# A change to a kernel

A Trainium2 kernel in Tile for eight cores. Each change is traced through the code before it is run; then its result is given, and at the end why.

## The inputs

From the reference program:

~~~python
kernel_name = 'mk_prb_d1_jaxref_r4_564115'
~~~

The reference program's inputs, by name, type and shape, before any split over the cores:

~~~text
L0_attn_x: bfloat16 [8, 1024, 256]
L0_attn_Wq: bfloat16 [256, 256]
L0_attn_bq: bfloat16 [256]
L0_attn_Wk: bfloat16 [256, 256]
L0_attn_bk: bfloat16 [256]
L0_attn_Wv: bfloat16 [256, 256]
L0_attn_bv: bfloat16 [256]
L0_attn_Wo: bfloat16 [256, 256]
L0_attn_bo: bfloat16 [256]
L0_attn_g1: bfloat16 [256]
L0_attn_b1: bfloat16 [256]
L0_attn_W1: bfloat16 [256, 1024]
L0_attn_c1: bfloat16 [1024]
L0_attn_W2: bfloat16 [1024, 256]
L0_attn_c2: bfloat16 [256]
L0_attn_g2: bfloat16 [256]
L0_attn_b2: bfloat16 [256]
L0_ffn_gate_w: bfloat16 [8, 256]
L0_ffn_expert_w: bfloat16 [8, 256, 256]
~~~

## The kernel

This version passes the check below.

~~~python
import ml_dtypes
import numpy as np
from concourse import bass, mybir
from concourse.libnrt import (
    PhysicalAddress,
    get_dma_mask_from_physical,
    logical_to_physical_core_id,
)
BF = mybir.dt.bfloat16
F32 = mybir.dt.float32
I32 = mybir.dt.int32
U32 = mybir.dt.uint32
ALU = mybir.AluOpType
ACTF = mybir.ActivationFunctionType
AX = mybir.AxisListType
S, D, H, HD, FFN, E, NT = 1024, 256, 16, 16, 1024, 8, 8
WIN = 160
PAD = 64
EPS = 1e-5
RANGE = 60
PRO = (64, 0)
def input_shard_spec():
    return {"L0_attn_x": (("core_a", "core_b", "hbm"), None, None)}
def _tables(nc):
    p = np.arange(128)[:, None]
    c = np.arange(32)[None, :]
    first = np.zeros((128, 128), np.float32)
    first[0] = 1.0
    tab = np.concatenate(
        [
            np.eye(128),
            c >= p % 32,
            c <= p % 32,
            first,
            np.broadcast_to(E - np.arange(E), (128, E)),
            (p % 64) // 16 == np.arange(4)[None, :],
            p < np.arange(128)[None, :],
            np.ones((128, 128)),
            np.broadcast_to(128 * np.arange(8), (128, 8)),
            np.broadcast_to(128 * np.tril(np.ones((8, 8)), -1).reshape(-1), (128, 64)),
            np.broadcast_to(np.arange(16), (128, 16)),
        ],
        axis=1,
    )
    return nc.inline_tensor(tab.astype(ml_dtypes.bfloat16), name="tab")
def _band(nc):
    d = np.arange(640)[None, :] - 256 - np.arange(128)[:, None]
    return nc.inline_tensor(np.where(np.abs(d) <= 64, 0.0, -1e30).astype(ml_dtypes.bfloat16), name="band")
def kernel(tc, ins, outs):
    nc = tc.nc
    out = outs[0]
    x = ins["L0_attn_x"]
    V, A, P, PE, SP = nc.vector, nc.scalar, nc.gpsimd, nc.tensor, nc.sync
    from contextlib import ExitStack
    es = ExitStack()
    with es:
        cp = es.enter_context(tc.sbuf_pool(name="const", bufs=1))
        wk = es.enter_context(tc.sbuf_pool(name="work", bufs=3))
        ps_s = es.enter_context(tc.psum_pool(name="ps_s", bufs=2))
        ps_m = es.enter_context(tc.psum_pool(name="ps_m", bufs=2))
        ps_av = es.enter_context(tc.psum_pool(name="ps_av", bufs=2))
        ET = mybir.EngineType
        es_ms = ExitStack()
        es_ms.enter_context(tc.manual_schedule(engines={ET.Pool, ET.SP, ET.PE}))
        def ct(shape, dt, name):
            return cp.tile(shape, dt, name=name)
        def zero(eng, ap):
            eng.memset(ap.bitcast(F32), 0.0)
        xt = ct([128, NT, D], BF, "xt")
        xv = x[:, :, :].rearrange("o (t p) d -> p (o t) d", p=128)
        tab = ct([128, 676], BF, "tabb")
        A.dma_start(out=tab[:], in_=_tables(nc)[:, :])
        for c in range(4):
            SP.dma_start(out=xt[:, 2 * c : 2 * c + 2, :], in_=xv[:, 2 * c : 2 * c + 2, :])
        def load_w(name, kt, n, eng):
            t = ct([128, kt, n], BF, name)
            eng.dma_start(out=t[:], in_=ins[name][:, :].rearrange("(k p) n -> p k n", p=128))
            return t
        ident = tab[:, 0:128]
        tri = tab[:, 128:192].rearrange("p (a c) -> p a c", a=2)
        firstrow = tab[:, 192:320]
        etab = tab[:, 320:328]
        upper = tab[:, 332:460]
        ones = tab[:, 460:588]
        thr = tab[:, 588:596]
        below = tab[:, 596:660].rearrange("p (e f) -> p e f", f=E)
        slot = tab[:, 660:676]
        Wk = load_w("L0_attn_Wk", 2, D, A)
        Wq = load_w("L0_attn_Wq", 2, D, A)
        Wv = load_w("L0_attn_Wv", 2, D, SP)
        def load_pp(name, k):
            t = ct([128, k], BF, name + "_b")
            SP.dma_start(out=t[:], in_=ins[name][:].rearrange("(k p) -> p k", p=128))
            return t
        def load_bc(name):
            t = ct([128, D], BF, name + "_r")
            SP.dma_start(out=t[:], in_=ins[name][:].partition_broadcast(128))
            return t
        def load_row(name):
            t = ct([1, D], BF, name + "_r")
            SP.dma_start(out=t[:], in_=ins[name][:].unsqueeze(0))
            return t
        bqb = load_pp("L0_attn_bq", 2)
        Wo = load_w("L0_attn_Wo", 2, D, SP)
        bvb = load_pp("L0_attn_bv", 2)
        bo = load_row("L0_attn_bo")
        gw = ct([E, D], BF, "gw")
        SP.dma_start(out=gw[:], in_=ins["L0_ffn_gate_w"][:, :])
        ew = ct([128, E, 2, D], BF, "ew")
        ewv = ins["L0_ffn_expert_w"][:, :, :].rearrange("e (f p) h -> p e f h", p=128)
        for c in range(2):
            SP.dma_start(out=ew[:, 4 * c : 4 * c + 4], in_=ewv[:, 4 * c : 4 * c + 4])
        W1 = load_w("L0_attn_W1", 2, FFN, SP)
        b1b = load_pp("L0_attn_b1", 2)
        g1b = load_pp("L0_attn_g1", 2)
        c1b = load_pp("L0_attn_c1", 8)
        c2 = load_row("L0_attn_c2")
        b1r = load_row("L0_attn_b1")
        b2 = load_bc("L0_attn_b2")
        g2 = load_bc("L0_attn_g2")
        W2 = load_w("L0_attn_W2", 8, D, SP)
        kx = ct([128, 2, 2, 16, 4, 32], BF, "kx")
        vs = ct([128, 4, NT, 4, 17], BF, "vs")
        vbdf = [ct([128, 4352], BF, f"vbd{hf}") for hf in range(2)]
        vbd = [v[:].rearrange("p (i s t g d) -> p i s t g d", i=4, s=4, t=4, g=4) for v in vbdf]
        qT = ct([128, 2, S + 2 * PAD], BF, "qT")
        nhalf = ct([128, 8], F32, "nhalf")
        epst = ct([128, 1], F32, "epst")
        sel = ct([128, 4], F32, "sel")
        bq = ct([128, 2], F32, "bq")
        g1 = ct([128, 2], F32, "g1")
        c1 = ct([128, 8], F32, "c1")
        xn = ct([128, NT, D], BF, "xn")
        xnT = ct([128, 2, S], BF, "xnT")
        es_at = ExitStack()
        atp = es_at.enter_context(tc.sbuf_pool(name="attn", bufs=1))
        NPT = 4
        PT = [atp.tile([128, 2, 4, 576], BF, name=f"PT{i}") for i in range(NPT)]
        wz = ct([128, 512], BF, "wz")
        zero(V, wz[:])
        P.memset(epst[:], EPS)
        P.memset(nhalf[:], -0.5)
        dummy = ct([128, 4], F32, "dummy")
        A.activation(dummy[:, 0:1], epst[:], ACTF.Sqrt)
        zero(P, qT[:, :, 0:PAD])
        zero(P, qT[:, :, PAD + S :])
        zero(P, vbdf[0][:])
        P.memset(vs[:, :, :, :, 16:17], 1.0)
        P.tensor_copy(sel[:], tab[:, 328:332])
        zero(P, vbdf[1][:])
        P.tensor_copy(bq[:], bqb[:])
        for t in PT:
            zero(P, t[:, 0, :, 0:64])
            zero(P, t[:, 0, :, 224:352])
            zero(P, t[:, 1, :, 160:288])
            zero(P, t[:, 1, :, 448:512])
        P.tensor_copy(g1[:], g1b[:])
        P.tensor_copy(c1[:], c1b[:])
        cb1 = ct([128, D], BF, "cb1")
        zero(P, cb1[:])
        P.tensor_tensor(out=cb1[0:1, :], in0=c2[:], in1=b1r[:], op=ALU.add)
        NJ = 15
        xs = nc.dram_tensor("xs", [NJ * 128, D], BF)
        ys = nc.dram_tensor("ys", [NJ * 128, D], BF)
        SP.dma_start(out=xs[:, :].rearrange("(j p) d -> p j d", p=128),
                     in_=wz[:, 0:D].unsqueeze(1).to_broadcast([128, NJ, D]))
        wps = ps_av.tile([128, 512], F32, name="av")
        for n in range(26):
            PE.matmul(wps[:], lhsT=wz[:, 0:128], rhs=wz[:], start=True, stop=True)
        mv0 = [wk.tile([128, 2, 2], F32, name=f"mv0{c}") for c in range(4)]
        sds = {}
        def ln0_stats(c):
            for j in range(2):
                st = wk.tile([128, 6], F32, name="st0")
                V.bn_stats(out=st[:], in_=xt[:, 2 * c + j, :])
                V.bn_aggr(out=mv0[c][:, j, :], in_=st[:])
            sds[c] = wk.tile([128, 2], F32, name="sd")
            A.activation(sds[c][:], mv0[c][:, :, 1], ACTF.Sqrt, bias=epst[:])
            if c == 3:
                A.activation(dummy[:, 2:4], sds[c][:], ACTF.Exp, scale=-1.0)
        def ln0_apply(c):
            V.reciprocal(out=mv0[c][:, :, 1], in_=sds[c][:])
            tp = ps_m.tile([128, 2, 256], BF, name="mm")
            for j in range(2):
                t = 2 * c + j
                V.tensor_scalar(
                    out=xn[:, t, :], in0=xt[:, t, :], scalar1=mv0[c][:, j, 0:1], scalar2=mv0[c][:, j, 1:2],
                    op0=ALU.subtract, op1=ALU.mult,
                )
                for k in range(2):
                    PE.transpose(
                        tp[:, k, 128 * j : 128 * j + 128],
                        xn[:, t, 128 * k : 128 * k + 128], ident,
                    )
            A.copy(xnT[:, :, 256 * c : 256 * c + 256], tp[:])
        def proj(hf, pts=(0, 1)):
            cs = slice(512 * hf, 512 * hf + 512)
            for pt in pts:
                pk = ps_s.tile([128, 2, 512], F32, name="s")
                for w, W in enumerate((Wk, Wq)):
                    for k in range(2):
                        PE.matmul(pk[:, w], lhsT=W[:, k, 128 * pt : 128 * pt + 128],
                                  rhs=xnT[:, k, cs], start=k == 0, stop=k == 1)
                kT = wk.tile([128, 16, 32], BF, name="kT")
                A.copy(kT[:].rearrange("p b j -> p (b j)"), pk[:, 0])
                for i in range(4):
                    V.tensor_scalar_mul(kx[:, hf, pt, :, i, :], kT[:], sel[:, i : i + 1])
                qo = qT[:, pt, PAD + 512 * hf : PAD + 512 * hf + 512]
                A.activation(qo, pk[:, 1], ACTF.Identity, bias=bq[:, pt : pt + 1])
        def vproj(t):
            pv = ps_av.tile([128, 4, 4, 16], F32, name="av")
            for k in range(2):
                PE.matmul(pv[:], lhsT=xnT[:, k, 128 * t : 128 * t + 128],
                          rhs=Wv[:, k, :].rearrange("p (g i d) -> p i g d", g=4, i=4),
                          start=k == 0, stop=k == 1)
            if t % 2:
                A.copy(vs[:, :, t, :, 0:16], pv[:])
            else:
                V.tensor_copy(vs[:, :, t, :, 0:16], pv[:])
        vdram = [nc.dram_tensor(f"vdram{hf}", [128, 1088], BF) for hf in range(2)]
        def vspread(hf):
            ts = slice(4 * hf, 4 * hf + 4)
            SP.dma_start(out=vdram[hf].rearrange("p (i t n) -> p i t n", i=4, t=4),
                         in_=vs[:, :, ts].rearrange("p i t g d -> p i t (g d)"))
            for i in range(4):
                SP.dma_start(
                    out=vbd[hf][32 * i : 32 * i + 32, i].rearrange("j s t g d -> j s (t g d)"),
                    in_=vdram[hf].rearrange("(s j) (i n) -> j i s n", s=4, i=4)[:, i])
        gT = ct([128, 2, E], BF, "gT")
        oh = ct([128, NT + 1, E], BF, "oh")
        P.memset(oh[:, NT, :], 0.0)
        posi = ct([128, NT], U32, "posi")
        tei = ct([1, 16], I32, "tei")
        xsb = ct([128, NJ, D], BF, "xsb")
        def gate_transpose():
            gp = ps_m.tile([128, 2, E], BF, name="mm")
            for k in range(2):
                PE.transpose(gp[:, k, :], gw[:, 128 * k : 128 * k + 128], ident[0:E, 0:E])
            A.copy(gT[:], gp[:])
        def gate_scores():
            sc = ps_m.tile([128, NT, E], F32, name="mm")
            for t in range(NT):
                for k in range(2):
                    PE.matmul(sc[:, t, :], lhsT=xnT[:, k, 128 * t : 128 * t + 128], rhs=gT[:, k, :],
                              start=k == 0, stop=k == 1)
            scs = wk.tile([128, NT, E], F32, name="scs")
            V.tensor_copy(scs[:], sc[:])
            mx = wk.tile([128, NT], F32, name="mx")
            V.tensor_reduce(out=mx[:], in_=scs[:], axis=AX.X, op=ALU.max)
            eq = wk.tile([128, NT, E], F32, name="eq")
            eb = etab.unsqueeze(1).to_broadcast([128, NT, E])
            V.tensor_tensor(out=eq[:], in0=scs[:], in1=mx[:].unsqueeze(2).to_broadcast([128, NT, E]), op=ALU.is_ge)
            V.tensor_tensor(out=eq[:], in0=eq[:], in1=eb, op=ALU.mult)
            code = wk.tile([128, NT], F32, name="code")
            V.tensor_reduce(out=code[:], in_=eq[:], axis=AX.X, op=ALU.max)
            V.tensor_tensor(out=oh[:, 0:NT, :], in0=code[:].unsqueeze(2).to_broadcast([128, NT, E]), in1=eb, op=ALU.is_equal)
        def gate_sort():
            rk = ps_m.tile([128, NT + 1, E], F32, name="mm")
            PE.matmul(rk[:], lhsT=upper, rhs=oh[:], start=True, stop=False)
            for t in range(NT):
                PE.matmul(rk[:, t + 1 :, :], lhsT=ones, rhs=oh[:, t : t + 1, :].to_broadcast([128, NT - t, E]),
                          start=False, stop=t == NT - 1)
            rks = wk.tile([128, NT + 1, E], F32, name="rks")
            V.tensor_copy(rks[:], rk[:])
            w = wk.tile([128, 16, E], F32, name="gw0")
            tl = wk.tile([128, E], F32, name="tl")
            V.tensor_tensor(out=w[:, 0:E, :], in0=rks[:, NT, :].unsqueeze(2).to_broadcast([128, E, 8]),
                            in1=thr.unsqueeze(1).to_broadcast([128, E, 8]), op=ALU.is_gt)
            V.tensor_reduce(out=tl[:], in_=w[:, 0:E, :], axis=AX.X, op=ALU.add)
            bs = wk.tile([128, E], F32, name="bs")
            V.tensor_tensor(out=w[:, 0:E, :], in0=below, in1=tl[:].unsqueeze(1).to_broadcast([128, E, E]), op=ALU.mult)
            V.tensor_reduce(out=bs[:], in_=w[:, 0:E, :], axis=AX.X, op=ALU.add)
            po = wk.tile([128, NT, E], F32, name="po")
            V.tensor_tensor(out=po[:], in0=rks[:, 0:NT, :], in1=bs[:].unsqueeze(1).to_broadcast([128, NT, E]), op=ALU.add)
            V.tensor_tensor(out=po[:], in0=po[:], in1=oh[:, 0:NT, :], op=ALU.mult)
            pos = wk.tile([128, NT], F32, name="pos")
            V.tensor_reduce(out=pos[:], in_=po[:], axis=AX.X, op=ALU.add)
            V.tensor_copy(posi[:], pos[:])
            sent = []
            for t in range(NT):
                d = P.indirect_dma_start(
                    out=xs[:, :], out_offset=bass.IndirectOffsetOnAxis(ap=posi[:, t : t + 1], axis=0),
                    in_=xn[:, t, :], in_offset=None)
                for o in sent:
                    tc.declare_no_dep(d.ins, o.ins, reason="distinct rows")
                sent.append(d)
            en = wk.tile([1, E], F32, name="en")
            V.tensor_single_scalar(en[:], bs[0:1, :], 1.0 / 128.0, op=ALU.mult)
            V.tensor_tensor(out=en[:], in0=en[:], in1=tl[0:1, :], op=ALU.add)
            V.tensor_tensor(out=w[0:1], in0=slot[0:1, :].unsqueeze(2).to_broadcast([1, 16, E]),
                            in1=en[:].unsqueeze(1).to_broadcast([1, 16, E]), op=ALU.is_ge)
            te = wk.tile([1, 16], F32, name="te")
            V.tensor_reduce(out=te[:], in_=w[0:1], axis=AX.X, op=ALU.add)
            V.tensor_single_scalar(te[:], te[:], float(E - 1), op=ALU.min)
            V.tensor_copy(tei[:], te[:])
        def load_sorted():
            for h in range(2):
                js = slice(8 * h, min(8 * h + 8, NJ))
                SP.dma_start(out=xsb[:, js, :], in_=xs[:, :].rearrange("(j p) d -> p j d", p=128)[:, js])
        weT = ct([128, E, 2, D], BF, "weT")
        xnb = ct([128, NT, D], BF, "xnb")
        base = ct([128, NT, D], BF, "base")
        c1f = ct([128, 8], F32, "c1f")
        W1g = ct([128, 2, FFN], BF, "W1g")
        dg1 = ct([128, 2, 128], BF, "dg1")
        def fold_wo():
            ro = wk.tile([128, D], BF, name="ro")
            rp = ps_m.tile([128, D], F32, name="mm")
            for k in range(2):
                PE.matmul(rp[:], lhsT=bvb[:, k : k + 1].to_broadcast([128, 128]), rhs=Wo[:, k, :],
                          start=k == 0, stop=False)
            PE.matmul(rp[:], lhsT=firstrow[0:1, :], rhs=bo[:], start=False, stop=True)
            A.copy(ro[:], rp[:])
            V.tensor_tensor(out=xnb[:], in0=xn[:], in1=ro[:].unsqueeze(1).to_broadcast([128, NT, D]), op=ALU.add)
        def fold_w1():
            c1p = ps_m.tile([128, 8], F32, name="mm")
            for f in range(8):
                for k in range(2):
                    PE.matmul(c1p[:, f : f + 1], lhsT=W1[:, k, 128 * f : 128 * f + 128], rhs=b1b[:, k : k + 1],
                              start=k == 0, stop=k == 1)
            V.tensor_tensor(out=c1f[:], in0=c1p[:], in1=c1[:], op=ALU.add)
            for k in range(2):
                V.tensor_scalar_mul(W1g[:, k, :], W1[:, k, :], g1[:, k : k + 1])
                V.tensor_scalar_mul(dg1[:, k, :], ident, g1[:, k : k + 1])
        def we_transpose(e):
            tp = ps_m.tile([128, 2, D], BF, name="mm")
            for k in range(2):
                for f in range(2):
                    PE.transpose(tp[:, k, 128 * f : 128 * f + 128], ew[:, e, f, 128 * k : 128 * k + 128], ident)
            if e % 2:
                A.copy(weT[:, e], tp[:])
            else:
                V.tensor_copy(weT[:, e], tp[:])
        def base_part(c):
            ts = slice(2 * c, 2 * c + 2)
            P.tensor_tensor(out=base[:, ts], in0=xn[:, ts], in1=xt[:, ts], op=ALU.add)
        n1T = ct([128, 2, S], BF, "n1T")
        rec = ct([128, NT, H], F32, "rec")
        obs, ots, us, mvs = {}, {}, {}, {}
        def pwin(tb, pr):
            return PT[tb % NPT][:, pr].rearrange("p g (k c) -> p g k c", c=288)[:, :, :, PRO[pr] : PRO[pr] + WIN]
        def scores(tb, pr, pt):
            v = pwin(tb, pr)
            sp = ps_s.tile([128, 2, 512], F32, name="s")
            for kk in range(2):
                kb = 4 * tb + 2 * pr + kk
                w0 = 32 * kb
                for rr in range(2):
                    PE.matmul(
                        sp[:, rr, WIN * kk : WIN * kk + WIN],
                        lhsT=kx[64 * rr : 64 * rr + 64, kb // 16, pt, kb % 16].rearrange("p i j -> p (i j)"),
                        rhs=qT[64 * rr : 64 * rr + 64, pt, w0 : w0 + WIN],
                        start=True, stop=True,
                    )
            A.activation(v[:, 2 * pt : 2 * pt + 2],
                         sp[:, :, 0 : 2 * WIN].rearrange("p r (k c) -> p r k c", c=WIN),
                         ACTF.Exp, scale=0.25)
        def mask(tb, pr):
            v = pwin(tb, pr)
            for a in range(2):
                (P if a and tb > 3 else V).tensor_tensor(
                    out=v[:, :, :, 128 * a : 128 * a + 32], in0=v[:, :, :, 128 * a : 128 * a + 32],
                    in1=tri[:, a, :].unsqueeze(1).unsqueeze(1).to_broadcast([128, 4, 2, 32]), op=ALU.mult)
        def attend(t, g, av):
            kbs = list(range(max(0, 4 * t - 2), min(31, 4 * t + 5) + 1))
            for n, kb in enumerate(kbs):
                tb, kk = kb // 4, kb % 4
                half = t - (tb - 1 if kk < 2 else tb)
                c0 = 256 * (kk % 2) + 128 * half
                PE.matmul(av[:, g], lhsT=PT[tb % NPT][:, kk // 2, g, c0 : c0 + 128],
                          rhs=vbd[kb // 16][:, :, kb % 4, kb // 4 % 4, g, :], start=n == 0, stop=n == len(kbs) - 1)
        def norm(t, av):
            avv = av[:].rearrange("p g i d -> p (g i) d")
            V.reciprocal(out=rec[:, t, :].unsqueeze(2), in_=avv[:, :, 16:17])
            obs[t] = wk.tile([128, H, HD], BF, name="ob")
            V.tensor_tensor(out=obs[t][:], in0=avv[:, :, 0:16],
                            in1=rec[:, t, :].unsqueeze(2).to_broadcast([128, H, HD]), op=ALU.mult)
        def o_transpose(t):
            tp = ps_m.tile([128, 2, 128], BF, name="mm")
            ob = obs[t][:].rearrange("p h d -> p (h d)")
            for k in range(2):
                PE.transpose(tp[:, k, :], ob[:, 128 * k : 128 * k + 128], ident)
            ots[t] = wk.tile([128, 2, 128], BF, name="OT")
            if t < 5:
                A.copy(ots[t][:], tp[:])
            else:
                V.tensor_copy(ots[t][:], tp[:])
        def o_proj(t):
            pa = ps_m.tile([128, D], F32, name="mm")
            for k in range(2):
                PE.matmul(pa[:], lhsT=ots[t][:, k, :], rhs=Wo[:, k, :], start=k == 0, stop=k == 1)
            us[t] = wk.tile([128, D], F32, name="u")
            V.tensor_tensor(out=us[t][:], in0=pa[:], in1=xnb[:, t, :], op=ALU.add)
            st = wk.tile([128, 6], F32, name="st1")
            mvs[t] = wk.tile([128, 2], F32, name="mv1")
            V.bn_stats(out=st[:], in_=us[t][:])
            V.bn_aggr(out=mvs[t][:], in_=st[:])
            V.tensor_scalar_add(mvs[t][:, 1:2], mvs[t][:, 1:2], EPS)
            P.tensor_tensor(out=mvs[t][:, 1:2], in0=mvs[t][:, 1:2], in1=nhalf[:, 0:1], op=ALU.pow)
        n1s = {}
        def ln1(t):
            n1s[t] = wk.tile([128, D], BF, name="n1")
            V.tensor_scalar(out=n1s[t][:], in0=us[t][:], scalar1=mvs[t][:, 0:1], scalar2=mvs[t][:, 1:2],
                            op0=ALU.subtract, op1=ALU.mult)
        def n1_transpose(t):
            th = ps_m.tile([128, 2, 128], BF, name="mm")
            for k in range(2):
                PE.transpose(th[:, k, :], n1s[t][:, 128 * k : 128 * k + 128], ident)
            if t < 4:
                A.copy(n1T[:, :, 128 * t : 128 * t + 128], th[:])
            else:
                V.tensor_copy(n1T[:, :, 128 * t : 128 * t + 128], th[:])
        ysb = ct([128, NJ, D], BF, "ysb")
        xsTs = {}
        regs = []
        def load_experts():
            _, vals = nc.values_load_multi_w_load_instructions(
                tei[0:1, 0:NJ], engines=[mybir.EngineType.PE], min_val=0, max_val=E - 1,
                skip_runtime_bounds_check_because="clamped to E - 1 above, and a sum of 0/1 flags is not negative")
            regs.extend(vals)
        def job_transpose(p):
            n = min(2, NJ - 2 * p)
            tp = ps_m.tile([128, 2, 2, 128], BF, name="mm")
            for q in range(n):
                for k in range(2):
                    PE.transpose(tp[:, q, k, :], xsb[:, 2 * p + q, 128 * k : 128 * k + 128], ident)
            xsTs[p] = wk.tile([128, 2, 2, 128], BF, name="xsT")
            A.copy(xsTs[p][:, 0:n], tp[:, 0:n])
        def job_matmul(p):
            n = min(2, NJ - 2 * p)
            pm = ps_m.tile([128, 2, D], F32, name="mm")
            for q in range(n):
                for k in range(2):
                    PE.matmul(pm[:, q], lhsT=xsTs[p][:, q, k, :], rhs=weT[:, bass.ds(regs[2 * p + q], 1), k, :],
                              start=k == 0, stop=k == 1)
            V.tensor_tensor(out=ysb[:, 2 * p : 2 * p + n, :], in0=pm[:, 0:n],
                            in1=b2[:].unsqueeze(1).to_broadcast([128, n, D]), op=ALU.add)
            if p in (3, 7):
                js = slice(8 * (p // 4), 2 * p + n)
                SP.dma_start(out=ys[:, :].rearrange("(j p) d -> p j d", p=128)[:, js], in_=ysb[:, js])
        def expert_gather(t):
            P.indirect_dma_start(
                out=base[:, t, :], out_offset=None,
                in_=ys[:, :], in_offset=bass.IndirectOffsetOnAxis(ap=posi[:, t : t + 1], axis=0),
                compute_op=ALU.add)
        ln0_stats(0)
        ln0_stats(1)
        ln0_apply(0)
        ln0_stats(2)
        ln0_apply(1)
        ln0_stats(3)
        ln0_apply(2)
        ln0_apply(3)
        for c in range(4):
            base_part(c)
        gate_transpose()
        for t in range(4):
            vproj(t)
        vspread(0)
        proj(0)
        gate_scores()
        vproj(4)
        scores(0, 0, 0)
        vproj(5)
        vproj(6)
        scores(0, 0, 1)
        mask(0, 0)
        vproj(7)
        vspread(1)
        scores(0, 1, 0)
        gate_sort()
        load_sorted()
        scores(0, 1, 1)
        mask(0, 1)
        proj(1, [0])
        scores(1, 0, 0)
        fold_wo()
        scores(1, 0, 1)
        mask(1, 0)
        proj(1, [1])
        scores(1, 1, 0)
        we_transpose(0)
        scores(1, 1, 1)
        mask(1, 1)
        jobs = list(range(8))
        pend = []
        def job_step():
            if jobs:
                j = jobs.pop(0)
                job_transpose(j)
                pend.append(j)
            if len(pend) > 1 or (pend and not jobs):
                job_matmul(pend.pop(0))
        okc = ct([128, NT], F32, "okc")
        flag = ct([1, 1], I32, "flag")
        def guard_tile(t):
            lo = wk.tile([128, H], F32, name="lo")
            V.tensor_single_scalar(lo[:], rec[:, t, :], 2.0**-RANGE, op=ALU.is_ge)
            V.scalar_tensor_tensor(out=lo[:], in0=rec[:, t, :], scalar=2.0**RANGE, in1=lo[:],
                                   op0=ALU.is_le, op1=ALU.mult)
            V.tensor_reduce(out=okc[:, t : t + 1], in_=lo[:], axis=AX.X, op=ALU.add)
        def guard_flag():
            okb = wk.tile([128, NT], BF, name="okb")
            V.tensor_copy(okb[:], okc[:])
            cnt = ps_m.tile([1, NT], F32, name="mm")
            PE.matmul(cnt[:], lhsT=ones[:, 0:1], rhs=okb[:], start=True, stop=True)
            cs = wk.tile([1, 1], F32, name="cs")
            V.tensor_reduce(out=cs[:], in_=cnt[:], axis=AX.X, op=ALU.add)
            V.tensor_copy(flag[:], cs[:])
        band = _band(nc)
        GT = ct([128, 4, 8, 256], BF, "GT")
        def ffn1(c, f2s=range(4)):
            for f2 in f2s:
                pf = ps_s.tile([128, 2, 512], F32, name="s")
                for w in range(2):
                    f = 2 * f2 + w
                    for k in range(2):
                        PE.matmul(pf[:, w, 0:256], lhsT=W1g[:, k, 128 * f : 128 * f + 128],
                                  rhs=n1T[:, k, 256 * c : 256 * c + 256], start=k == 0, stop=k == 1)
                for w in range(2):
                    f = 2 * f2 + w
                    A.activation(GT[:, c, f, :], pf[:, w, 0:256], ACTF.Gelu_apprx_tanh, bias=c1f[:, f : f + 1])
        def safe_attention(chunks):
            with tc.sbuf_pool(name="safe", bufs=1) as sf:
                ef = ew[:].rearrange("p e f h -> p (e f h)")
                bc = ef[:, 0:768].bitcast(F32)
                u = ef[:, 768:1280].bitcast(F32)
                kc = ef[:, 1280:1664].rearrange("p (c b j) -> p c b j", c=3, b=4)
                qc = ef[:, 1664:1792]
                ob = ef[:, 1792:2048].rearrange("p (g i d) -> p g i d", g=4, i=4)
                oT = ef[:, 2048:2304].rearrange("p (k q) -> p k q", k=2)
                n1 = ef[:, 2304:2560]
                n1c = ef[:, 2560:3072].rearrange("p (k q) -> p k q", k=2)
                w1c = ef[:, 3072:3328].rearrange("p (k q) -> p k q", k=2)
                xf = xsb[:].rearrange("p j d -> p (j d)")
                sc = xf[:, 0:1536].bitcast(F32).rearrange("p (r n) -> p r n", r=2)
                pb = xf[:, 1536:2304].rearrange("p (r n) -> p r n", r=2)
                pT = xf[:, 2304:3072].rearrange("p (r n) -> p r n", r=2)
                bias = xf[:, 3072:3712]
                A.dma_start(out=bias, in_=band[:, :])
                vc = sf.tile([128, 3, 2, 17], BF, name="vc")
                mx = sf.tile([128, 2], F32, name="smx")
                rc = sf.tile([128, 2], F32, name="rc")
                st = sf.tile([128, 6], F32, name="sst")
                mv = sf.tile([128, 2], F32, name="smv")
                def bound(v, hi):
                    return v.with_bounds(min_val=0, max_val=hi)
                with tc.For_i(0, NT, 1) as t:
                    T0 = bound(t - ((t + 7) >> 3) - ((t + 1) >> 3), NT - 3)
                    V.tensor_copy(bc, bias[:, bass.ds(bound((T0 - t) * 128 + 256, 256), 384)])
                    with tc.For_i(0, 8, 1) as n:
                        pt, i = bound(n >> 2, 1), bound(n % 4, 3)
                        V.tensor_copy(qc, qT[:, bass.ds(pt, 1), bass.ds(t * 128 + PAD, 128)]
                                      .rearrange("p o q -> p (o q)"))
                        for c in range(3):
                            Tc = T0 + c
                            V.tensor_copy(kc[:, c], kx[:, bass.ds(bound(Tc >> 2, 1), 1), bass.ds(pt, 1),
                                                       bass.ds(bound((Tc % 4) * 4, 12), 4), bass.ds(i, 1), :]
                                          .rearrange("p a b k i j -> p (a b k) (i j)"))
                        V.tensor_copy(vc[:], vs[:, bass.ds(i, 1), bass.ds(T0, 3), bass.ds(bound(pt * 2, 2), 2), :]
                                      .rearrange("p o t g d -> p (o t) g d"))
                        sp = ps_s.tile([128, 2, 512], F32, name="s")
                        for rr in range(2):
                            rows = slice(64 * rr, 64 * rr + 64)
                            PE.matmul(sp[:, rr, 0:384], lhsT=qc[rows], rhs=kc[rows], start=True, stop=True)
                        V.scalar_tensor_tensor(out=sc, in0=sp[:, :, 0:384], scalar=0.25,
                                               in1=bc.unsqueeze(1).to_broadcast([128, 2, 384]),
                                               op0=ALU.mult, op1=ALU.add)
                        V.tensor_reduce(out=mx[:], in_=sc, axis=AX.X, op=ALU.max)
                        V.tensor_tensor(out=sc, in0=sc,
                                        in1=mx[:].unsqueeze(2).to_broadcast([128, 2, 384]), op=ALU.subtract)
                        A.activation(pb, sc, ACTF.Exp)
                        tp = ps_m.tile([128, 2, 384], BF, name="mm")
                        for rr in range(2):
                            for c in range(3):
                                cs = slice(128 * c, 128 * c + 128)
                                PE.transpose(tp[:, rr, cs], pb[:, rr, cs], ident)
                        V.tensor_copy(pT, tp[:])
                        av = ps_s.tile([128, 2, 17], F32, name="s")
                        for rr in range(2):
                            for c in range(3):
                                PE.matmul(av[:, rr], lhsT=pT[:, rr, 128 * c : 128 * c + 128],
                                          rhs=vc[:, c, rr, :], start=c == 0, stop=c == 2)
                        V.reciprocal(out=rc[:].unsqueeze(2), in_=av[:, :, 16:17])
                        V.tensor_tensor(out=ob[:, bass.ds(bound(pt * 2, 2), 2), bass.ds(i, 1), :]
                                        .rearrange("p g o d -> p g (o d)"), in0=av[:, :, 0:16],
                                        in1=rc[:].unsqueeze(2).to_broadcast([128, 2, HD]), op=ALU.mult)
                    tp = ps_m.tile([128, 2, 128], BF, name="mm")
                    obf = ob.rearrange("p g i d -> p (g i d)")
                    for k in range(2):
                        PE.transpose(tp[:, k, :], obf[:, 128 * k : 128 * k + 128], ident)
                    V.tensor_copy(oT, tp[:])
                    pa = ps_m.tile([128, D], F32, name="mm")
                    for k in range(2):
                        PE.matmul(pa[:], lhsT=oT[:, k, :], rhs=Wo[:, k, :], start=k == 0, stop=k == 1)
                    V.tensor_tensor(out=u, in0=pa[:], in1=xnb[:, bass.ds(t, 1), :].rearrange("p o d -> p (o d)"), op=ALU.add)
                    V.bn_stats(out=st[:], in_=u)
                    V.bn_aggr(out=mv[:], in_=st[:])
                    V.tensor_scalar_add(mv[:, 1:2], mv[:, 1:2], EPS)
                    P.tensor_tensor(out=mv[:, 1:2], in0=mv[:, 1:2], in1=nhalf[:, 0:1], op=ALU.pow)
                    V.tensor_scalar(out=n1, in0=u, scalar1=mv[:, 0:1], scalar2=mv[:, 1:2],
                                    op0=ALU.subtract, op1=ALU.mult)
                    th = ps_m.tile([128, 2, 128], BF, name="mm")
                    for k in range(2):
                        PE.transpose(th[:, k, :], n1[:, 128 * k : 128 * k + 128], ident)
                    V.tensor_copy(n1T[:, :, bass.ds(t * 128, 128)], th[:])
                if chunks:
                    b1c = sf.tile([128, 1], F32, name="b1c")
                    with tc.For_i(0, 8 * chunks, 1) as n:
                        c, f = bound(n >> 3, chunks - 1), bound(n % 8, 7)
                        V.tensor_copy(n1c, n1T[:, :, bass.ds(bound(c * 256, 256 * chunks - 256), 256)])
                        V.tensor_copy(w1c, W1g[:, :, bass.ds(bound(f * 128, 896), 128)])
                        V.tensor_copy(b1c[:], c1f[:, bass.ds(f, 1)])
                        pf = ps_m.tile([128, 256], F32, name="mm")
                        for k in range(2):
                            PE.matmul(pf[:], lhsT=w1c[:, k, :], rhs=n1c[:, k], start=k == 0, stop=k == 1)
                        A.activation(GT[:, bass.ds(c, 1), bass.ds(f, 1), :].rearrange("p a b n -> p (a b n)"), pf[:],
                                     ACTF.Gelu_apprx_tanh, bias=b1c[:])
        fin = ct([128, NT, D], BF, "fin")
        parts = [[t] for t in range(NT)]
        mv2, cgs, negs, sts = {}, {}, {}, {}
        p2s = {}
        def ffn2_mm(c):
            for t in parts[c]:
                if c in (0, 1, 4, 5):
                    p2 = ps_av.tile([128, D], F32, name="av")
                elif c in (2, 3, 7):
                    p2 = ps_m.tile([128, D], F32, name="mm")
                else:
                    p2 = ps_s.tile([128, D], F32, name="s")
                p2s[t] = p2
                PE.matmul(p2[:], lhsT=firstrow, rhs=cb1[:], start=True, stop=False)
                for k in range(2):
                    PE.matmul(p2[:, 128 * k : 128 * k + 128], lhsT=n1T[:, k, 128 * t : 128 * t + 128],
                              rhs=dg1[:, k, :], start=False, stop=False)
                for f in range(8):
                    PE.matmul(p2[:], lhsT=GT[:, t // 2, f, 128 * (t % 2) : 128 * (t % 2) + 128], rhs=W2[:, f, :],
                              start=False, stop=f == 7)
        def ffn2_redo(tiles):
            with tc.sbuf_pool(name="redo", bufs=1) as sf:
                ef = ew[:].rearrange("p e f h -> p (e f h)")
                gc, wc = ef[:, 3328:3584], ef[:, 3584:3840]
                for t in tiles:
                    PE.matmul(p2s[t][:], lhsT=firstrow, rhs=cb1[:], start=True, stop=False)
                    for k in range(2):
                        PE.matmul(p2s[t][:, 128 * k : 128 * k + 128], lhsT=n1T[:, k, 128 * t : 128 * t + 128],
                                  rhs=dg1[:, k, :], start=False, stop=False)
                with tc.For_i(0, 8, 1) as n:
                    f = n.with_bounds(min_val=0, max_val=7)
                    V.tensor_copy(gc, GT[:, 0, bass.ds(f, 1), :].rearrange("p b n -> p (b n)"))
                    V.tensor_copy(wc, W2[:, bass.ds(f, 1), :].rearrange("p b n -> p (b n)"))
                    for t in tiles:
                        PE.matmul(p2s[t][:], lhsT=gc[:, 128 * t : 128 * t + 128], rhs=wc, start=False, stop=True)
        on_act = (5,)
        def ffn2_bn(t):
            sts[t] = wk.tile([128, 6], F32, name="st2")
            V.bn_stats(out=sts[t][:], in_=p2s[t][:])
        def ffn2_aggr(t):
            mv2[t] = mv = wk.tile([128, 2], F32, name="mv2")
            V.bn_aggr(out=mv[:], in_=sts[t][:])
            V.tensor_scalar_add(mv[:, 1:2], mv[:, 1:2], EPS)
            P.tensor_tensor(out=mv[:, 1:2], in0=mv[:, 1:2], in1=nhalf[:, 0:1], op=ALU.pow)
            if t in on_act:
                negs[t] = wk.tile([128, 2], F32, name="nm")
                V.tensor_single_scalar(negs[t][:, 0:1], mv[:, 0:1], -1.0, op=ALU.mult)
                A.activation(negs[t][:, 1:2], negs[t][:, 0:1], ACTF.Identity, scale=mv[:, 1:2])
                cgs[t] = wk.tile([128, D], BF, name="cg")
                A.activation(cgs[t][:], p2s[t][:], ACTF.Identity, scale=mv[:, 1:2], bias=negs[t][:, 1:2])
        def ffn2_cg(t):
            cgs[t] = wk.tile([128, D], BF, name="cg")
            V.scalar_tensor_tensor(out=cgs[t][:], in0=p2s[t][:], scalar=mv2[t][:, 0:1], in1=g2[:],
                                   op0=ALU.subtract, op1=ALU.mult)
        def ffn2_fin(t):
            if t in on_act:
                V.tensor_tensor(out=cgs[t][:], in0=cgs[t][:], in1=g2[:], op=ALU.mult)
                V.tensor_tensor(out=fin[:, t, :], in0=cgs[t][:], in1=base[:, t, :], op=ALU.add)
            else:
                V.scalar_tensor_tensor(out=fin[:, t, :], in0=cgs[t][:], scalar=mv2[t][:, 1:2], in1=base[:, t, :],
                                       op0=ALU.mult, op1=ALU.add)
            SP.dma_start(out=out[0].rearrange("(t p) d -> p t d", p=128)[:, t : t + 1], in_=fin[:, t : t + 1])
        def gather(cc, c):
            tiles = parts[c]
            ts = slice(tiles[0], tiles[-1] + 1)
            for arm in tc.SwitchCoreId([mybir.EngineType.Pool, mybir.EngineType.SP], n=256):
                node = arm.logical // 128
                r = arm.logical % 8
                lead = arm.logical % 128 - r
                dst = logical_to_physical_core_id(lead, node, trn_type="TRN2")
                if r == 0:
                    total = 0
                    for q in range(1, 8):
                        src = logical_to_physical_core_id(lead + q, node, trn_type="TRN2")
                        total += bin(get_dma_mask_from_physical(src, dst)).count("1")
                    cc.wait_inc(cc.sems[c], total, acquire=[recv[:, :, ts]])
                    for t in tiles:
                        SP.dma_start(
                            out=out[1:8].rearrange("q (t p) d -> p t q d", p=128)[:, t],
                            in_=recv[:, 1:8, t])
                else:
                    pa = PhysicalAddress.from_phys(dst)
                    mask = get_dma_mask_from_physical(arm.pa.phys, dst)
                    cc.remote_dma(
                        recv[:, r, ts], fin[:, ts],
                        remote_sem=cc.sems[c], pid=pa.pnc, routing_id=pa.rid, dma_engine_mask=mask)
        fill = []
        def filler(n=1):
            for _ in range(n):
                if fill:
                    fill.pop(0)()
        def step(t):
            if t < NT:
                av = ps_av.tile([128, 4, 4, 17], F32, name="av")
            if t == 3:
                load_experts()
            if 2 <= t:
                ln1(t - 2)
            for q in range(4):
                if t + 2 < NT:
                    scores(t + 2, q // 2, q % 2)
                    if q % 2:
                        mask(t + 2, q // 2)
                if t < NT:
                    attend(t, q, av)
                if q == 1 and 1 <= t <= NT:
                    o_transpose(t - 1)
                if q == 2 and 1 <= t <= NT:
                    o_proj(t - 1)
                filler()
                if q == 2:
                    for g in {6: (0, 1, 2), 7: (3, 4)}.get(t, ()):
                        expert_gather(g)
            if 2 <= t:
                n1_transpose(t - 2)
            if t < NT:
                norm(t, av)
                guard_tile(t)
        def ffn1_part(c, f2):
            return lambda: ffn1(c, [f2])
        for t in range(6):
            if t == 0:
                fill += [lambda e=e: we_transpose(e) for e in range(1, 8)] + [fold_w1]
            if t == 3:
                fill += [job_step] * 9
            step(t)
        assert not fill, len(fill)
        fill += [ffn1_part(c, f2) for c in range(2) for f2 in range(4)]
        step(6)
        step(7)
        es_at.close()
        recv = es.enter_context(tc.sbuf_pool(name="late", bufs=1)).tile([128, 8, NT, D], BF, name="recv")
        with tc.collective(replica_groups=[list(range(8))], shared_outs=[recv[:]], sems=len(parts)) as cc:
            cc.wait_entry_barrier(synchronizes=[recv[:]])
            fill += [ffn1_part(2, f2) for f2 in range(4)]
            filler()
            expert_gather(5)
            o_transpose(7)
            ln1(6)
            filler()
            o_proj(7)
            expert_gather(6)
            expert_gather(7)
            n1_transpose(6)
            filler()
            guard_flag()
            filler()
            ln1(7)
            ffn2_mm(0)
            ffn2_mm(1)
            n1_transpose(7)
            good = nc.values_load(flag[0:1, 0:1], min_val=0, max_val=S * H,
                                  skip_runtime_bounds_check_because="a sum of S * H flags that are 0 or 1")
            with tc.If(good < S * H):
                safe_attention(3)
                ffn2_redo([0, 1])
            es_ms.close()
            with tc.manual_schedule(engines={ET.Pool, ET.SP, ET.PE, ET.Activation, ET.DVE}):
                ffn1(3, [0, 1])
                ffn2_mm(2)
                ffn2_mm(3)
                ffn1(3, [2, 3])
                for t in range(4, NT):
                    ffn2_mm(t)
                for op in (
                    "b0 a0 c0 b1 f0 a1 g0 c1 b2 f1 a2 g1 c2 b3 f2 a3 g2 c3 f3 g3 b4 a4 c4 b5 f4 a5 g4 "
                    "b6 a6 c6 f5 g5 f6 g6 b7 a7 c7 f7 g7"
                ).split():
                    do = {"b": ffn2_bn, "a": ffn2_aggr, "c": ffn2_cg, "f": ffn2_fin,
                          "g": lambda t: gather(cc, t)}[op[0]]
                    do(int(op[1]))
~~~

## The check

Each version is built for the chip and then run in the instruction-level simulator with its race detector on. The run must end, and the outputs must be finite and agree with the reference within bounds. A version can fail by a data race, a semaphore race, a deadlock, NaN or inf, wrong values, a read of memory that it has not written, or a refusal by the build. The simulator fills memory that was never written with NaN and refuses most reads of bytes that still belong to an earlier tile. Tile gives a tile its slot at its first write; tiles of one tag take their slots in the order in which the code first writes them, while other ready work may be reordered; a deadlock over slots is found when the kernel is built.

## Change 1, to the kernel above

~~~diff
--- before.py
+++ after.py
@@ -57,8 +57,8 @@
         cp = es.enter_context(tc.sbuf_pool(name="const", bufs=1))
         wk = es.enter_context(tc.sbuf_pool(name="work", bufs=3))
         ps_s = es.enter_context(tc.psum_pool(name="ps_s", bufs=2))
-        ps_m = es.enter_context(tc.psum_pool(name="ps_m", bufs=2))
-        ps_av = es.enter_context(tc.psum_pool(name="ps_av", bufs=2))
+        ps_m = es.enter_context(tc.psum_pool(name="ps_m", bufs=3))
+        ps_av = es.enter_context(tc.psum_pool(name="ps_av", bufs=1))
         ET = mybir.EngineType
         es_ms = ExitStack()
         es_ms.enter_context(tc.manual_schedule(engines={ET.Pool, ET.SP, ET.PE}))
@@ -622,9 +622,9 @@
         p2s = {}
         def ffn2_mm(c):
             for t in parts[c]:
-                if c in (0, 1, 4, 5):
+                if c in (0, 5):
                     p2 = ps_av.tile([128, D], F32, name="av")
-                elif c in (2, 3, 7):
+                elif c in (1, 2, 3, 4, 7):
                     p2 = ps_m.tile([128, D], F32, name="mm")
                 else:
                     p2 = ps_s.tile([128, D], F32, name="s")
~~~

### Trace

1. The diff has two hunks.
   - Pools: `ps_m` goes from `bufs=2` to 3 (tag `mm`), and `ps_av` from 2 to 1 (tag `av`).
   - `ffn2_mm`: tile 0 and tile 5 stay on `av`. Tiles 1 and 4 move from `av` to `mm`, joining 2, 3 and 7. Tile 6 stays on `s`.
   - No shape, semaphore or index changes.

2. PSUM space. The largest `s` tile is `[128, 2, 512]` F32, 4096 bytes, so 2 banks × 2 slots = 4. The largest `mm` tiles are `pm` `[128, 2, D]` F32 and `tp` `[128, 2, 2, 128]` BF, 2048 and 1024 bytes, so one bank × 3 = 3. The `av` tiles are at most the 2048-byte `wps`; one bank. The sum 4 + 3 + 1 = 8 equals the eight banks the Trainium skill's PSUM page gives. It fits exactly, as 4 + 2 + 2 did.

3. One `av` slot at the start. `wps` has 26 matmuls and no reader, so it is freed after the last. Then `vproj(0)` writes `pv`, `V.tensor_copy(vs[:, :, t, :, 0:16], pv[:])` reads it, and `vproj(1)` on PE waits for that copy. Does any such copy need a later PE instruction? It needs only its own `pv` and `vs` columns 0:16. `vproj(4)` to `vproj(7)` behave alike. This costs time only.

4. One `av` slot in the steps. In `step(1)`, `attend(1, 0, av)` must wait for `norm(0, av)`, which reads the previous `av` for `rec` and `obs`. `norm(0)` needs `attend(0, 3)`, earlier on PE, plus work slots for `ob` (3 buffers). The `ob` of tile t is consumed by `o_transpose(t)` in the next step, so a slot for `norm(t)` was freed by `o_transpose(t-3)`. `norm(7)` frees the slot for `ffn2_mm(0)`, after `o_transpose(7)` in PE order. No cycle.

5. Tile 1 on `mm`. `ffn2_mm(1)` takes one of three slots, and keeps it until `c1`, `V.scalar_tensor_tensor(out=cgs[t][:], in0=p2s[t][:], ...)`. Next on the tag are `th` of `n1_transpose(7)`, then inside the `If` `tp` (inner loop), `tp`, `pa`, `th` and `pf`. Could one of these need tile 1's slot, whose release lies after the `If`? Each of the later tiles is evacuated by the line after its matmuls: `V.tensor_copy(pT, tp[:])`, `V.tensor_copy(oT, tp[:])`, the add into `u`, the copy into `n1T`, the Gelu. So at most two slots are needed, and 3 − 1 = 2 stay free, the number the old `ps_m` had. Slots are taken from a free pool, so the held one is skipped; under strict rotation the third tile would meet it and block. The free-pool rule closes this, though it is the thinnest point.

6. `ffn2_redo([0, 1])` restarts `p2s[0]` and `p2s[1]` with `start=True` over the full `[128, D]` output, then accumulates. They sit in different banks, one `av`, one `mm`, so neither `first_mm` clears the other's bits, per the skill's PSUM page. Values are unaffected.

7. The tail, with all five engines in code order. After the `If`, `mm` holds tile 1. `ffn2_mm(2)` and `ffn2_mm(3)` fill the other two. `ffn2_mm(4)` waits on PE for `c1`; `ffn2_mm(5)` for `c0`; `ffn2_mm(6)` for an `s` slot freed by a Gelu; `ffn2_mm(7)` for `c2`.
   DVE runs `b0 a0 c0 b1 f0 a1 c1 b2 f1 a2 c2 b3 ... b4`. Does anything up to `c2` need PE work after tile 3? `b2` needs tile 2, issued before the wait. The Pool `pow` of `a1` precedes `g0` and that of `a2` precedes `g1`. `b4` comes after `c2`. So each wait is met by already issuable work.

8. ACT in the tail: `ffn1(3, [2, 3])` stands on PE before `ffn2_mm(4)`, so its Gelus finish ahead of tile 5's `on_act` reads. `cgs[5]` reads the `av` slot refilled only after `c0`. Core 0's `cc.wait_inc` for `g0` waits on other cores' tile 0, which need nothing from core 0's later work. Closed.

9. Weighing: banks sum to exactly eight, matmul flags and readers are unchanged, and every slot wait points to earlier-issuable work. The riskiest access is tile 1's `mm` slot held across the `If`; the two free slots and the prompt evacuations such as `V.tensor_copy(pT, tp[:])` close it. A pass is forecast, the residual risk being a slot deadlock.

Verdict before the run: it passes the check (chance of passing: 77 in 100).

### Result

The version deadlocked.

~~~text
concourse.bass_interp.DeadlockException: Deadlock detected!
Tile mm_1629 (needed by I-1592, BassTileLoopBlock from kernel.py::548) is waiting for a slot of tag 'mm' (without tag= or offset=, a tile's tag is its name) of pool 'ps_m' (bufs=3); only 1 of that tag's slots is held (by mm_1559), but this control-flow block can't start until as many are free as its body uses.
If the tiles on a line above must be live at the same time, raise bufs= for their tag or give some of them another tag.
Core 0, ins I-1664, BassTileLoopBlock from kernel.py::609 deadlocked waiting for instruction I-1662, InstTensorCopy from kernel.py::606 to complete in instruction I-1664
Core 0, ins I-1664, BassTileLoopBlock from kernel.py::609 deadlocked waiting for instruction I-1597, BassTileBranchHintPlaceholder from kernel.py::548 to start in instruction I-1664
Core 0, ins I-1664, BassTileLoopBlock from kernel.py::609 deadlocked waiting for instruction I-1660, InstMatmult from kernel.py::605 to start in instruction I-1664
Core 0, ins I-1664, BassTileLoopBlock from kernel.py::609 deadlocked waiting for instruction I-1594, BassTileBranchHintPlaceholder from kernel.py::548 to start in instruction I-1664
Core 0, ins I-1664, BassTileLoopBlock from kernel.py::609 deadlocked waiting for instruction I-1609, BassTileBranchHintPlaceholder from kernel.py::551 to start in instruction I-1664
Core 0, ins I-1664, BassTileLoopBlock from kernel.py::609 deadlocked waiting for instruction I-1606, BassTileBranchHintPlaceholder from kernel.py::551 to start in instruction I-1664
Core
~~~

## Trying a fix

The first line says that the loop block I-1592 (line 548) needs `mm_1629`. Of `ps_m`'s 3 slots `mm_1559` holds one, and the block cannot start until as many are free as its body uses. Two are free, so the body counts three. It writes four `mm` tiles: inner `tp`, outer `tp`, `pa`, `th`. `mm_1559` is likely tile 1: its last reader, `c1`, stands after the `If`, while `cnt` and the earlier transposes are evacuated before it. The hunk moving tile 1 to `mm` set this off. The I-1664 lines follow from it; the list is cut at "Core". A repair must leave `mm` empty at the `If`. `av` has one slot, held by tile 0, and the loop uses `s`; so `ffn2_mm(1)` moves behind the `If`, and the redo takes tile 0 only.

~~~diff
--- before.py
+++ after.py
@@ -766,5 +766,4 @@
             ln1(7)
             ffn2_mm(0)
-            ffn2_mm(1)
             n1_transpose(7)
             good = nc.values_load(flag[0:1, 0:1], min_val=0, max_val=S * H,
@@ -772,7 +771,8 @@
             with tc.If(good < S * H):
                 safe_attention(3)
-                ffn2_redo([0, 1])
+                ffn2_redo([0])
             es_ms.close()
             with tc.manual_schedule(engines={ET.Pool, ET.SP, ET.PE, ET.Activation, ET.DVE}):
+                ffn2_mm(1)
                 ffn1(3, [0, 1])
                 ffn2_mm(2)
~~~

At the `If` only tile 0 is held, on `av`, which no loop body allocates; all three `mm` slots can be free. Tile 1 then reads `n1T` and `GT` already repaired, so it needs no redo. Afterwards tiles 1, 2 and 3 fill `mm`; tile 4 waits for `c1` and tile 7 for `c2`, both fed by matmuls already issued. Banks stay 4 + 3 + 1 = 8. The remaining risk is a further slot wait hidden by the first, which seems small. Chance of passing: 90 in 100.

The patched version passed the check.

The run confirms that the build and the check pass once no `mm` tile is carried into the `If`; the patched version was not run on a chip. The patch cures the fault and keeps both pool sizes and tile 1 on `mm`. It gives up issuing tile 1's matmuls ahead of the `If`. The words "must leave `mm` empty" were too strict: with tile 1 held on `mm`, a loop body that claims only two `mm` slots would also fit.

## Why change 1 failed

A control-flow block claims, before it starts, as many slots of a tag as its body uses; the rule comes from the message's first line. A slot that is held by a tile which the body does not use, and whose release stands behind the block, cannot be part of that claim.

In the passing kernel the loop's `mm` tiles were scheduled over two slots, so the count is evidently not simply the four names. Tiles 0 and 1 then lay on `av`, and both `mm` slots were free at the loop.

On a chip. The build stops while the instructions are being ordered, so no program exists and nothing reaches a chip.

The trace in hindsight. Step 5 asked the right question and answered it by the wrong rule. It assumed that slots in the loop are taken tile by tile, so that "at most two slots are needed, and 3 − 1 = 2 stay free". Prompt evacuation, such as `V.tensor_copy(pT, tp[:])`, did not bring the block's claim down to two. Step 9 rested on the same assumption.

Comparing the `mm` tiles written under the outer `For_i` with the slots left beside the tile kept live from `ffn2_mm(1)` to `c1` would have shown a possible shortage. In the patched version that tile is first written behind the `If`, and the comparison no longer has a held tile in it.

Step 8 speaks of `cc.wait_inc` as waiting. By default it executes nothing; the later SP transfer that reads `recv` waits for the count. Step 2's second-largest `mm` tile should be `[128, 2, 384]` BF, 1536 bytes; the bank sum of eight stands.

To carry over. When a change leaves a pool tile live across a Tile loop or `If` whose body does not use it, count the slots of its tag that the block's body uses, and, where no tile of the body holds one yet, require that many free beside the held tile before the block starts, however soon each tile in the body is evacuated.
